# A change to a kernel

A Trainium2 kernel in raw Bass. Each change is traced through the code before it is run; then its result is given, and at the end why.

## The inputs

From the reference program:

~~~python
kernel_name = 'mk_dlrm_tower_d1_rec_r8_7ca2cd'
~~~

The reference program's inputs, by name, type and shape:

~~~text
dense_ctx: float32 [512, 16]
ids: int32 [512, 24]
tbl_0: float32 [1000, 16]
tbl_1: float32 [1000, 16]
tbl_2: float32 [1000, 16]
tbl_3: float32 [1000, 16]
tbl_4: float32 [125000, 16]
tbl_5: float32 [1250, 16]
tbl_6: float32 [1000, 16]
tbl_7: float32 [1000, 16]
tbl_8: float32 [1250, 16]
tbl_9: float32 [1250, 16]
tbl_10: float32 [1000, 16]
tbl_11: float32 [12500, 16]
tbl_12: float32 [12500, 16]
tbl_13: float32 [125000, 16]
tbl_14: float32 [1000, 16]
tbl_15: float32 [1000, 16]
tbl_16: float32 [12500, 16]
tbl_17: float32 [12500, 16]
tbl_18: float32 [1000, 16]
tbl_19: float32 [1000, 16]
tbl_20: float32 [125000, 16]
tbl_21: float32 [12500, 16]
tbl_22: float32 [1250, 16]
tbl_23: float32 [125000, 16]
W_top1: float32 [208, 512]
b_top1: float32 [512]
W_top2: float32 [512, 256]
b_top2: float32 [256]
W_top3: float32 [256, 1]
L0_rec_W0: float32 [576, 64]
L0_rec_W1: float32 [1536, 64]
L0_rec_W2: float32 [1536, 64]
~~~

## The kernel

This version passes the check below.

~~~python
from contextlib import ExitStack
import numpy as np
import concourse.bass as bass
from concourse import mybir
B, F, D = 512, 24, 16
H = 64
SIZES = [16] * 2 + [32] * 15
UNITS = len(SIZES)
STARTS = [sum(SIZES[:u]) for u in range(UNITS)]
LAST = UNITS - 1
ACT_STORES = {0: 2, 1: 3, 2: 4}
FIRST_STORES = 2
OWN_STORES = FIRST_STORES + len(ACT_STORES)
LATE = 2
UB = max(SIZES)
NS = UB // 2 * D
NU = 2 * NS
U, V, I, J = 8, 16, 3, 4
ROW = UB * I * D
COLS = B * F // 128
AXB, RXB, XCB = 4, 3, 6
GB = 8
FH = F // 2
GC = (FH + 1) * GB
M1, M2 = 512, 256
Q1, Q2 = M1 // 128, M2 // 128
BODY = STARTS[LAST]
def dlrm_tower(nc, table, ids, dense_t, w0a, w0b, w1, w2, wt1, bt1, wt2, bt2, wt3,
               sel, eye, mask, x0_rows, out):
    f32, i32 = mybir.dt.float32, mybir.dt.int32
    ALU, ACT, AX = mybir.AluOpType, mybir.ActivationFunctionType, mybir.AxisListType
    def products(u, jj, i):
        return 6 * u + 3 * jj + i + 1
    with ExitStack() as ctx:
        def sb(name, shape, dt=f32):
            return ctx.enter_context(nc.sbuf_tensor(name, shape, dt))
        def psum(name, shape):
            return ctx.enter_context(nc.psum_tensor(name, shape, f32))
        def sem(name):
            return ctx.enter_context(nc.semaphore(name))
        ids_sb = sb("ids_sb", [128, 2, COLS], i32)
        idx_sb = sb("idx_sb", [128, COLS], i32)
        w0a_sb = sb("w0a_sb", [128, I, H])
        w0b_sb = sb("w0b_sb", [128, I, H])
        w0_sb = sb("w0_sb", [128, I, H])
        w1_sb = sb("w1_sb", [128, I, J, H])
        w2_sb = sb("w2_sb", [128, FH, H])
        wt1a_sb = sb("wt1a_sb", [128, M1])
        wt1b_sb = sb("wt1b_sb", [H + D, M1])
        wt2_sb = sb("wt2_sb", [128, Q1, M2])
        wt3_sb = sb("wt3_sb", [128, Q2])
        bt1_sb = sb("bt1_sb", [128, Q1])
        bt2_sb = sb("bt2_sb", [128, Q2])
        sel_sb = sb("sel_sb", [128, J, 128])
        eye_sb = sb("eye_sb", [128, 128])
        mask_sb = sb("mask_sb", [128, GB])
        emb = sb("emb", [128, COLS, D])
        ax = sb("ax", [128, AXB, ROW])
        rx = sb("rx", [128, RXB, ROW])
        x0c = sb("x0c", [U * 4, XCB, GB, I, D])
        x0i = sb("x0i", [U * 4, I, GB, D])
        z1 = sb("z1", [128, 2, I, NU])
        x1_sb = sb("x1_sb", [128, 2, NS])
        z2 = sb("z2", [128, 2, 2, I, 2 * NU])
        x2_sb = sb("x2_sb", [128, NS])
        x2t = sb("x2t", [128, 2, 128])
        bd = sb("bd", [128, 2, 4, 2, FH + 1, GB])
        g_sb = sb("g_sb", [128, FH + 1, B])
        s1 = sb("s1", [128, B // 2])
        in_a = sb("in_a", [128, B])
        in_b = sb("in_b", [H + D, B])
        h1 = z2[:, 0, 0, 0:2].rearrange("p i n -> p (i n)").rearrange("p (q b) -> p q b", q=Q1)
        h2 = z2[:, 0, 0, 2].rearrange("p (q b) -> p q b", q=Q2)
        y_sb = sb("y_sb", [1, B])
        ring = psum("ring", [128, 4, 512])
        x1_ps = psum("x1_ps", [128, 512])
        x2_ps = psum("x2_ps", [128, 512])
        ps6 = psum("ps6", [128, 512])
        ps7 = psum("ps7", [128, 512])
        ids_in, mask_in, w0_in, consts_in, w1_in, w_in = (
            sem("ids_in"), sem("mask_in"), sem("w0_in"), sem("consts_in"), sem("w1_in"), sem("w_in"))
        idx_ready = sem("idx_ready")
        gathered = [sem("gathered_%d" % u) for u in range(UNITS)]
        stored = [sem("stored_%d" % u) for u in range(UNITS)]
        ax_in = [sem("ax_in_%d" % b) for b in range(AXB)]
        rx_in = [sem("rx_in_%d" % b) for b in range(RXB)]
        x0c_in = [sem("x0c_in_%d" % b) for b in range(XCB)]
        w0_ready = sem("w0_ready")
        z1_done, l1_done, x1_copied, s1_done = sem("z1_done"), sem("l1_done"), sem("x1_copied"), sem("s1_done")
        rep_done, z2_done, l2_done, x2_copied = sem("rep_done"), sem("z2_done"), sem("l2_done"), sem("x2_copied")
        x0_sorted, x0_turned, x2_turned, x2t_copied, bd_done = (
            sem("x0_sorted"), sem("x0_turned"), sem("x2_turned"), sem("x2t_copied"), sem("bd_done"))
        g_done, g_copied = sem("g_done"), sem("g_copied")
        in_ready_v = sem("in_ready_v")
        z3_done, z3_ready_v, z3_ready_a = sem("z3_done"), sem("z3_ready_v"), sem("z3_ready_a")
        h1_done, h1_ready_v, h1_ready_a = sem("h1_done"), sem("h1_ready_v"), sem("h1_ready_a")
        h2_done, h2_ready_v, h2_ready_a = sem("h2_done"), sem("h2_ready_v"), sem("h2_ready_a")
        y_done, y_ready, y_out = sem("y_done"), sem("y_ready"), sem("y_out")
        block = ctx.enter_context(nc.Block())
        def rows_of(u):
            m = SIZES[u] * I * D
            return x0_rows[u][0:V * m].rearrange("(v m) -> v m", m=m)
        def store(eng, u):
            n = SIZES[u]
            eng.wait_ge(gathered[u], 16 * I * n // 16)
            first = STARTS[u] * F // 128
            src = emb[:, first:first + I * n // 16].rearrange("p (h i) d -> p h (i d)", i=I)
            dst = rows_of(u).rearrange("(c h a) (b n) -> c (a b) h n", c=2, h=n // 16, b=n)
            eng.dma_start(dst[0], src).then_inc(stored[u], 16)
            eng.dma_start(dst[1][:, :, 0:2 * D], src[:, :, D:3 * D]).then_inc(stored[u], 16)
            eng.dma_start(dst[1][:, :, 2 * D:3 * D], src[:, :, 0:D]).then_inc(stored[u], 16)
        @block.sync
        def _(sp):
            def load(u):
                m = SIZES[u] * I * D
                rows = rows_of(u)
                sp.wait_ge(stored[u], 48)
                if u >= RXB:
                    sp.wait_ge(z1_done, u - RXB + 1)
                src = rows.rearrange("v (a n) -> v a n", a=1).to_broadcast([V, U, m])
                sp.dma_start(rx[:, u % RXB, 0:m], src).then_inc(rx_in[u % RXB], 16)
                if u >= AXB:
                    sp.wait_ge(z2_done, products(u - AXB, 1, I - 1))
                src = rows[0:U].rearrange("(a u) n -> a u n", a=1).to_broadcast([V, U, m])
                sp.dma_start(ax[:, u % AXB, 0:m], src).then_inc(ax_in[u % AXB], 16)
                if u >= XCB:
                    sp.wait_ge(x0_sorted, u - XCB + 1)
                q = SIZES[u] // GB
                sp.dma_start(x0c[0:q * U, u % XCB].rearrange("p b i d -> p (b i d)"),
                             rows[0:U].rearrange("u (q n) -> q u n", q=q)).then_inc(x0c_in[u % XCB], 16)
            sp.dma_start(ids_sb[:], ids).then_inc(ids_in, 16)
            sp.dma_start(w0a_sb[:], w0a).then_inc(w0_in, 16)
            sp.dma_start(w0b_sb[:], w0b).then_inc(w0_in, 16)
            sp.dma_start(mask_sb[:], mask).then_inc(mask_in, 16)
            sp.dma_start(sel_sb[:], sel).then_inc(consts_in, 16)
            sp.dma_start(eye_sb[:], eye).then_inc(consts_in, 16)
            sp.dma_start(w1_sb[:], w1).then_inc(w1_in, 16)
            for u in range(OWN_STORES):
                load(u)
            store(sp, OWN_STORES)
            for u in range(OWN_STORES, UNITS):
                if u + 1 < UNITS:
                    store(sp, u + 1)
                load(u)
            for dst, src in ((w2_sb, w2), (wt1a_sb, wt1[0:128]), (wt1b_sb, wt1[128:2 * H + H + D]),
                             (wt2_sb, wt2), (wt3_sb, wt3), (bt1_sb, bt1), (bt2_sb, bt2)):
                sp.dma_start(dst[:], src).then_inc(w_in, 16)
            sp.dma_start(in_b[H:H + D], dense_t).then_inc(w_in, 16)
            sp.wait_ge(y_ready, 2)
            sp.dma_start(out, y_sb[:]).then_inc(y_out, 16)
            sp.wait_ge(y_out, 16)
        @block.gpsimd
        def _(pool):
            pool.wait_ge(idx_ready, 1)
            for u in range(UNITS):
                first = STARTS[u] * F // 128
                for g in range(first, first + I * SIZES[u] // 16):
                    nc.gpsimd.indirect_dma_start(
                        out=emb[:, g, :], out_offset=None, in_=table[:, :],
                        in_offset=bass.IndirectOffsetOnAxis(ap=idx_sb[:, g:g + 1], axis=0),
                    ).then_inc(gathered[u], 16)
        @block.vector
        def _(dve):
            def layer1(u):
                n = SIZES[u]
                m = n * I * D
                dve.wait_ge(rx_in[u % RXB], 16 * (u // RXB + 1))
                dve.wait_ge(ax_in[u % AXB], 16 * (u // AXB + 1))
                if u >= 2:
                    dve.wait_ge(l1_done, u - 1)
                nc.vector.tensor_tensor(z1[:, u % 2, :, 0:n * D].rearrange("p i (b d) -> p i b d", d=D),
                                        ax[:, u % AXB, 0:m].rearrange("p (b i d) -> p i b d", i=I, d=D),
                                        rx[:, u % RXB, 0:m].rearrange("p (b i d) -> p i b d", i=I, d=D),
                                        ALU.mult).then_inc(z1_done, 1)
            def layer2(u, jj):
                n = SIZES[u]
                dve.wait_ge(rep_done, 2 * u + jj + 1)
                if jj == 0 and u >= 2:
                    dve.wait_ge(l2_done, u - 1)
                for i in range(I):
                    left = ax[:, u % AXB, 0:n * I * D].rearrange("p (b i d) -> p i b d", i=I, d=D)[:, i]
                    left = left.rearrange("p (a b) d -> p a b d", a=1).to_broadcast([128, 2, n, D])
                    nc.vector.tensor_tensor(
                        z2[:, u % 2, jj, i, 0:2 * n * D].rearrange("p (e s n) -> p e s n", e=2, s=2),
                        ring[:, 2 * jj:2 * jj + 2, 0:n * D].rearrange("p s (e n) -> p e s n", e=2),
                        left, ALU.mult).then_inc(z2_done, 1)
            def s1_by_sample(first, end):
                n = SIZES[first]
                at = slice(STARTS[first], STARTS[end - 1] + n)
                half = slice(at.start // 2, at.stop // 2)
                for s in range(2):
                    cp = nc.vector.tensor_copy(
                        in_a[0:H, at].rearrange("p (u s b) -> p u s b", s=2, b=n // 2)[:, :, s],
                        s1[s * H:(s + 1) * H, half].rearrange("p (u b) -> p u b", b=n // 2))
                return cp
            dve.wait_ge(ids_in, 16)
            nc.vector.tensor_tensor(idx_sb[:], ids_sb[:, 0], ids_sb[:, 1], ALU.add).then_inc(idx_ready, 1)
            dve.wait_ge(w0_in, 32)
            nc.vector.tensor_tensor(w0_sb[:], w0a_sb[:], w0b_sb[:], ALU.add).then_inc(w0_ready, 1)
            layer1(0)
            for u in range(UNITS):
                n = SIZES[u]
                layer2(u, 0)
                if LATE <= u < LAST:
                    layer1(u + 1)
                if u == LAST:
                    dve.wait_ge(s1_done, LAST)
                    s1_by_sample(0, SIZES.count(SIZES[0]))
                    s1_by_sample(SIZES.count(SIZES[0]), LAST)
                layer2(u, 1)
                if u < LATE:
                    layer1(u + 1)
                dve.wait_ge(x1_copied, u + 1)
                nc.vector.reduce_sum(s1[:, STARTS[u] // 2:(STARTS[u] + n) // 2],
                                     x1_sb[:, u % 2, 0:n // 2 * D].rearrange("p (b d) -> p b d", d=D), AX.X)\
                    .then_inc(s1_done, 1)
            for first, end, units in ((0, BODY, LAST), (BODY, B, UNITS)):
                dve.wait_ge(g_copied, units)
                nc.vector.tensor_copy(in_a[H:2 * H, first:end], g_sb[H:2 * H, FH, first:end]).then_inc(in_ready_v, 1)
                if first == 0:
                    dve.wait_ge(s1_done, UNITS)
                    s1_by_sample(LAST, UNITS)
            dve.wait_ge(z3_done, 1)
            nc.vector.tensor_copy(in_b[0:H, B // 2:B], x2_ps[H:2 * H, 0:B // 2]).then_inc(z3_ready_v, 1)
            for q in range(1, Q1, 2):
                dve.wait_ge(h1_done, q + 1)
                nc.vector.tensor_scalar(h1[:, q], ring[:, q], bt1_sb[:, q:q + 1], 0.0,
                                        ALU.add, ALU.max).then_inc(h1_ready_v, 1)
            dve.wait_ge(h2_done, 2)
            for c in range(2):
                at = slice(c * B // 2, (c + 1) * B // 2)
                nc.vector.tensor_scalar(h2[:, 1, at], x2_ps[:, at], bt2_sb[:, 1:2], 0.0, ALU.add, ALU.max)\
                    .then_inc(h2_ready_v, 1)
            for c, bank in enumerate((ps6, ps7)):
                dve.wait_ge(y_done, c + 1)
                nc.vector.tensor_copy(y_sb[:, c * B // 2:(c + 1) * B // 2], bank[c * H:c * H + 1, 0:B // 2])\
                    .then_inc(y_ready, 1)
        @block.tensor
        def _(pe):
            def main1(u):
                ns = SIZES[u] // 2 * D
                pe.wait_ge(z1_done, u + 1)
                if u >= 1:
                    pe.wait_ge(x1_copied, u)
                for i in range(I):
                    for s in range(2):
                        mm = nc.tensor.matmul(x1_ps[s * H:(s + 1) * H, 0:ns], w0_sb[:, i],
                                              z1[:, u % 2, i, s * ns:(s + 1) * ns], start=(i == 0), stop=(i == I - 1))
                mm.then_inc(l1_done, 1)
            def replicate(u, jj):
                ns = SIZES[u] // 2 * D
                pe.wait_ge(x1_copied, u + 1)
                if u >= 1:
                    pe.wait_ge(z2_done, products(u - 1, jj, I - 1))
                for e in range(2):
                    for s in range(2):
                        at = slice(s * H, (s + 1) * H)
                        mm = nc.tensor.matmul(ring[:, 2 * jj + s, e * ns:(e + 1) * ns], sel_sb[at, 2 * jj + e],
                                              x1_sb[at, u % 2, 0:ns], start=True, stop=True)
                mm.then_inc(rep_done, 1)
            def main2(u, jj):
                ns = SIZES[u] // 2 * D
                if jj == 0 and u >= 1:
                    pe.wait_ge(x2_copied, u)
                for i in range(I):
                    pe.wait_ge(z2_done, products(u, jj, i))
                    for e in range(2):
                        for s in range(2):
                            at = slice((2 * e + s) * ns, (2 * e + s + 1) * ns)
                            mm = nc.tensor.matmul(x2_ps[s * H:(s + 1) * H, 0:ns], w1_sb[:, i, 2 * jj + e],
                                                  z2[:, u % 2, jj, i, at], start=(jj == 0 and i == 0 and e == 0),
                                                  stop=(jj == 1 and i == I - 1 and e == 1))
                if jj == 1:
                    mm.then_inc(l2_done, 1)
            def x0_by_column(u):
                q = SIZES[u] // GB
                pe.wait_ge(x0_sorted, u + 1)
                if u >= 1:
                    pe.wait_ge(bd_done, u)
                for i in range(I):
                    mm = nc.tensor.matmul(ps6[:, 256 + i * 32:256 + i * 32 + q * U], x0i[0:q * U, i].rearrange("p b d -> p (b d)"),
                                          eye_sb[0:q * U, 0:q * U], start=True, stop=True)
                mm.then_inc(x0_turned, 1)
            def x2_by_column(u):
                pe.wait_ge(x2_copied, u + 1)
                for g in range(SIZES[u] // 16):
                    tp = nc.tensor.transpose(ps6[:, g * 128:(g + 1) * 128],
                                             x2_sb[:, g * 128:(g + 1) * 128], eye_sb[:])
                tp.then_inc(x2_turned, 1)
            def outer_sums(u):
                groups = SIZES[u] // 16
                pe.wait_ge(bd_done, u + 1)
                if u >= 1:
                    pe.wait_ge(g_copied, u)
                for s in range(2):
                    for g in range(groups):
                        q = s * groups + g
                        for c in range(2):
                            mm = nc.tensor.matmul(ps7[c * H:(c + 1) * H, q * GC:(q + 1) * GC],
                                                  x2t[:, g, s * H:(s + 1) * H],
                                                  bd[:, u % 2, q, c].rearrange("p k b -> p (k b)"),
                                                  start=True, stop=True)
                mm.then_inc(g_done, 1)
            def mlp_in_a(q, first, end):
                nc.tensor.matmul(ring[:, q, first:end], wt1a_sb[:, q * 128:(q + 1) * 128],
                                 in_a[:, first:end], start=(first == 0), stop=False)
            pe.wait_ge(consts_in, 32)
            pe.wait_ge(w0_ready, 1)
            main1(0)
            replicate(0, 0)
            replicate(0, 1)
            pe.wait_ge(w1_in, 16)
            for u in range(LAST):
                main2(u, 0)
                if u >= LATE:
                    main1(u + 1)
                if u >= 1:
                    outer_sums(u - 1)
                if u >= LATE:
                    replicate(u + 1, 0)
                main2(u, 1)
                if u >= LATE:
                    replicate(u + 1, 1)
                x0_by_column(u)
                x2_by_column(u)
                if u < LATE:
                    main1(u + 1)
                    replicate(u + 1, 0)
                    replicate(u + 1, 1)
            main2(LAST, 0)
            outer_sums(LAST - 1)
            main2(LAST, 1)
            x0_by_column(LAST)
            pe.wait_ge(w_in, 16 * 8)
            pe.wait_ge(in_ready_v, 1)
            mlp_in_a(0, 0, BODY)
            mlp_in_a(1, 0, BODY)
            x2_by_column(LAST)
            mlp_in_a(2, 0, BODY)
            outer_sums(LAST)
            mlp_in_a(3, 0, BODY)
            pe.wait_ge(g_copied, UNITS)
            for k in range(FH):
                for c, bank in enumerate((x1_ps, x2_ps)):
                    mm = nc.tensor.matmul(bank[c * H:(c + 1) * H, 0:B // 2], w2_sb[:, k],
                                          g_sb[:, k, c * B // 2:(c + 1) * B // 2],
                                          start=(k == 0), stop=(k == FH - 1))
            mm.then_inc(z3_done, 1)
            pe.wait_ge(in_ready_v, 2)
            for q in range(Q1):
                mlp_in_a(q, BODY, B)
            pe.wait_ge(z3_ready_a, 1)
            pe.wait_ge(z3_ready_v, 1)
            for q in range(Q1):
                nc.tensor.matmul(ring[:, q], wt1b_sb[:, q * 128:(q + 1) * 128], in_b[:], start=False, stop=True)\
                    .then_inc(h1_done, 1)
            for m, bank in enumerate((x1_ps, x2_ps)):
                for q in range(Q1):
                    if m == 0:
                        pe.wait_ge((h1_ready_a, h1_ready_v)[q % 2], q // 2 + 1)
                    mm = nc.tensor.matmul(bank[:], wt2_sb[:, q, m * 128:(m + 1) * 128], h1[:, q],
                                          start=(q == 0), stop=(q == Q1 - 1))
                mm.then_inc(h2_done, 1)
            pe.wait_ge(h2_ready_a, 1)
            for c, bank in enumerate((ps6, ps7)):
                nc.tensor.matmul(bank[c * H:c * H + 1, 0:B // 2], wt3_sb[:, 0:1], h2[:, 0, c * B // 2:(c + 1) * B // 2],
                                 start=True, stop=False)
            for c, bank in enumerate((ps6, ps7)):
                pe.wait_ge(h2_ready_v, c + 1)
                nc.tensor.matmul(bank[c * H:c * H + 1, 0:B // 2], wt3_sb[:, 1:2], h2[:, 1, c * B // 2:(c + 1) * B // 2],
                                 start=False, stop=True).then_inc(y_done, 1)
        @block.scalar
        def _(act):
            def copy(dst, src):
                return nc.scalar.activation(dst, src, ACT.Copy)
            def x1_copy(u):
                ns = SIZES[u] // 2 * D
                act.wait_ge(l1_done, u + 1)
                if u >= 2:
                    act.wait_ge(rep_done, 2 * (u - 1))
                    act.wait_ge(s1_done, u - 1)
                copy(x1_sb[:, u % 2, 0:ns], x1_ps[:, 0:ns]).then_inc(x1_copied, 1)
            def x2_copy(u):
                ns = SIZES[u] // 2 * D
                act.wait_ge(l2_done, u + 1)
                if u >= 1:
                    act.wait_ge(x2_turned, u)
                copy(x2_sb[:, 0:ns], x2_ps[:, 0:ns]).then_inc(x2_copied, 1)
            def x2t_copy(u):
                act.wait_ge(x2_turned, u + 1)
                if u >= 1:
                    act.wait_ge(g_done, u)
                m = SIZES[u] // 16 * 128
                copy(x2t[:].rearrange("p g c -> p (g c)")[:, 0:m], ps6[:, 0:m]).then_inc(x2t_copied, 1)
            def x0_sort(u):
                q = SIZES[u] // GB
                act.wait_ge(x0c_in[u % XCB], 16 * (u // XCB + 1))
                if u >= 1:
                    act.wait_ge(x0_turned, u)
                copy(x0i[0:q * U], x0c[0:q * U, u % XCB].rearrange("p b i d -> p i b d")).then_inc(x0_sorted, 1)
            def bd_build(u):
                q = SIZES[u] // GB
                act.wait_ge(x0_turned, u + 1)
                if u >= 2:
                    act.wait_ge(g_done, u - 1)
                src = ps6[:, 256:256 + I * 32].rearrange("p (i x) -> p i x", i=I)[:, :, 0:q * U]
                src = src.rearrange("p i (n w) -> p n i w", w=4)
                for b in range(GB):
                    dst = bd[:, u % 2, 0:q, :, 0:FH, b].rearrange("p q c (i w) -> p (q c) i w", w=4)
                    cp = nc.scalar.activation(dst, src, ACT.Copy, scale=mask_sb[:, b:b + 1])
                cp.then_inc(bd_done, 1)
            def g_copy(u):
                q = SIZES[u] // GB
                act.wait_ge(g_done, u + 1)
                copy(g_sb[:, :, STARTS[u]:STARTS[u] + SIZES[u]].rearrange("p k (q b) -> p q k b", b=GB),
                     ps7[:, 0:q * GC].rearrange("p (q k b) -> p q k b", q=q, b=GB)).then_inc(g_copied, 1)
            act.wait_ge(mask_in, 16)
            copy(bd[:, :, :, :, FH, :].rearrange("p a q c b -> p (a q c) b"),
                 mask_sb[:].rearrange("p (a b) -> p a b", a=1).to_broadcast([128, 16, GB]))
            for u in range(FIRST_STORES):
                store(act, u)
            x1_copy(0)
            for u in range(UNITS):
                if u in ACT_STORES:
                    store(act, ACT_STORES[u])
                if LATE <= u < LAST:
                    x1_copy(u + 1)
                if u >= 1:
                    g_copy(u - 1)
                x0_sort(u)
                x2_copy(u)
                x2t_copy(u)
                bd_build(u)
                if u < LATE:
                    x1_copy(u + 1)
            g_copy(LAST)
            act.wait_ge(z3_done, 1)
            copy(in_b[0:H, 0:B // 2], x1_ps[0:H, 0:B // 2]).then_inc(z3_ready_a, 1)
            act.wait_ge(w_in, 16 * 8)
            for q in range(0, Q1, 2):
                act.wait_ge(h1_done, q + 1)
                nc.scalar.activation(h1[:, q], ring[:, q], ACT.Relu, bias=bt1_sb[:, q:q + 1])\
                    .then_inc(h1_ready_a, 1)
            act.wait_ge(h2_done, 1)
            nc.scalar.activation(h2[:, 0], x1_ps[:], ACT.Relu, bias=bt2_sb[:, 0:1]).then_inc(h2_ready_a, 1)
def kernel(**inputs):
    import concourse.bacc as _bacc
    from concourse.bass_utils import run_bass_kernel_spmd as _run
    x = {k: np.asarray(v) for k, v in inputs.items()}
    tables = [x[f"tbl_{f}"] for f in range(F)]
    starts = np.cumsum([0] + [t.shape[0] for t in tables[:-1]]).astype(np.int32)
    ids_g = np.zeros((128, 2, COLS), np.int32)
    for u, n in enumerate(SIZES):
        for g in range(I * n // 16):
            col = STARTS[u] * F // 128 + g
            for a in range(128 // n):
                f = 8 * (g % I) + 128 // n * (g // I) + a
                ids_g[a * n:(a + 1) * n, 0, col] = x["ids"][STARTS[u]:STARTS[u] + n, f]
                ids_g[a * n:(a + 1) * n, 1, col] = starts[f]
    w0 = x["L0_rec_W0"].reshape(F, F, H)
    w0a = np.zeros((V, U, I, H), w0.dtype)
    w0b = np.zeros((V, U, I, H), w0.dtype)
    for v in range(V):
        for u in range(U):
            for i in range(I):
                f, h = 8 * i + u, 8 * ((i + v // 8) % I) + v % 8
                w0a[v, u, i] = w0[f, h]
                if v >= 8:
                    w0b[v, u, i] = w0[h, f]
    w1 = x["L0_rec_W1"].reshape(I, U, J, V, H).transpose(3, 1, 0, 2, 4).reshape(128, I, J, H)
    w2 = x["L0_rec_W2"].reshape(I, 2, 4, H, H).transpose(1, 3, 0, 2, 4).reshape(128, FH, H)
    sel = np.zeros((2, H, J, V, U), np.float32)
    for h in range(H):
        sel[:, h, h // V, h % V, :] = 1
    mask = np.zeros((128, GB), np.float32)
    for p in range(128):
        mask[p, p // D] = 1
    arrays = {
        "table": np.concatenate(tables, axis=0),
        "ids": ids_g,
        "dense_t": x["dense_ctx"].T,
        "w0a": w0a.reshape(128, I, H), "w0b": w0b.reshape(128, I, H), "w1": w1, "w2": w2,
        "wt1": x["W_top1"], "bt1": x["b_top1"].reshape(Q1, 128).T,
        "wt2": x["W_top2"].reshape(Q1, 128, M2).transpose(1, 0, 2), "bt2": x["b_top2"].reshape(Q2, 128).T,
        "wt3": x["W_top3"].reshape(Q2, 128).T,
        "sel": sel.reshape(128, J, 128), "eye": np.eye(128, dtype=np.float32), "mask": mask,
    }
    arrays = {k: np.ascontiguousarray(v) for k, v in arrays.items()}
    nc = _bacc.Bacc("TRN2", target_bir_lowering=False, num_devices=1)
    aps = {k: nc.dram_tensor(k, v.shape, mybir.dt.from_np(v.dtype), kind="ExternalInput").ap()
           for k, v in arrays.items()}
    out = nc.dram_tensor("y", (B, 1), mybir.dt.float32, kind="ExternalOutput").ap()
    x0_rows = nc.dram_tensor("x0_rows", (UNITS, V * ROW), mybir.dt.float32).ap()
    dlrm_tower(nc, x0_rows=x0_rows, out=out.rearrange("b o -> o b"), **aps)
    r = _run(nc, [arrays], core_ids=[0])
    return r.results[0]["y"]
~~~

## The check

Each version is built for the chip and then run in the instruction-level simulator with its race detector on. The run must end, and the outputs must be finite and agree with the reference within bounds. A version can fail by a data race, a semaphore race, a deadlock, NaN or inf, wrong values, a read of memory that it has not written, or a refusal by the build. The simulator fills memory that was never written with NaN and refuses most reads of bytes that still belong to an earlier tile.

## Change 1, to the kernel above

~~~diff
--- before.py
+++ after.py
@@ -8,10 +8,12 @@
 UNITS = len(SIZES)
 STARTS = [sum(SIZES[:u]) for u in range(UNITS)]
 LAST = UNITS - 1
-ACT_STORES = {0: 2, 1: 3, 2: 4}
+ACT_STORES = {0: 2, 1: 3, 2: 4, 3: 5}
 FIRST_STORES = 2
 OWN_STORES = FIRST_STORES + len(ACT_STORES)
 LATE = 2
+SWITCH = 5
+PIECES = [2] * 2 + [4] * 4 + [2] * 11
 UB = max(SIZES)
 NS = UB // 2 * D
 NU = 2 * NS
@@ -29,8 +31,10 @@
                sel, eye, mask, x0_rows, out):
     f32, i32 = mybir.dt.float32, mybir.dt.int32
     ALU, ACT, AX = mybir.AluOpType, mybir.ActivationFunctionType, mybir.AxisListType
-    def products(u, jj, i):
-        return 6 * u + 3 * jj + i + 1
+    def products(u, i):
+        return I * u + i + 1
+    def landed(u, buffers):
+        return 16 * sum(PIECES[w] for w in range(u % buffers, u + 1, buffers))
     with ExitStack() as ctx:
         def sb(name, shape, dt=f32):
             return ctx.enter_context(nc.sbuf_tensor(name, shape, dt))
@@ -51,17 +55,17 @@
         wt3_sb = sb("wt3_sb", [128, Q2])
         bt1_sb = sb("bt1_sb", [128, Q1])
         bt2_sb = sb("bt2_sb", [128, Q2])
-        sel_sb = sb("sel_sb", [128, J, 128])
+        sel_sb = sb("sel_sb", [128, 2, 128])
         eye_sb = sb("eye_sb", [128, 128])
         mask_sb = sb("mask_sb", [128, GB])
         emb = sb("emb", [128, COLS, D])
         ax = sb("ax", [128, AXB, ROW])
         rx = sb("rx", [128, RXB, ROW])
         x0c = sb("x0c", [U * 4, XCB, GB, I, D])
-        x0i = sb("x0i", [U * 4, I, GB, D])
+        x0i = sb("x0i", [I * 32, GB, D])
         z1 = sb("z1", [128, 2, I, NU])
         x1_sb = sb("x1_sb", [128, 2, NS])
-        z2 = sb("z2", [128, 2, 2, I, 2 * NU])
+        z2 = sb("z2", [128, 2, I, J * NU])
         x2_sb = sb("x2_sb", [128, NS])
         x2t = sb("x2t", [128, 2, 128])
         bd = sb("bd", [128, 2, 4, 2, FH + 1, GB])
@@ -69,8 +73,8 @@
         s1 = sb("s1", [128, B // 2])
         in_a = sb("in_a", [128, B])
         in_b = sb("in_b", [H + D, B])
-        h1 = z2[:, 0, 0, 0:2].rearrange("p i n -> p (i n)").rearrange("p (q b) -> p q b", q=Q1)
-        h2 = z2[:, 0, 0, 2].rearrange("p (q b) -> p q b", q=Q2)
+        h1 = z2[:, 0, 0].rearrange("p (q b) -> p q b", q=Q1)
+        h2 = z2[:, 0, 1, 0:Q2 * B].rearrange("p (q b) -> p q b", q=Q2)
         y_sb = sb("y_sb", [1, B])
         ring = psum("ring", [128, 4, 512])
         x1_ps = psum("x1_ps", [128, 512])
@@ -88,8 +92,8 @@
         w0_ready = sem("w0_ready")
         z1_done, l1_done, x1_copied, s1_done = sem("z1_done"), sem("l1_done"), sem("x1_copied"), sem("s1_done")
         rep_done, z2_done, l2_done, x2_copied = sem("rep_done"), sem("z2_done"), sem("l2_done"), sem("x2_copied")
-        x0_sorted, x0_turned, x2_turned, x2t_copied, bd_done = (
-            sem("x0_sorted"), sem("x0_turned"), sem("x2_turned"), sem("x2t_copied"), sem("bd_done"))
+        x0i_zeroed, x0_sorted, x0_turned, x2_turned, x2t_copied, bd_done = (
+            sem("x0i_zeroed"), sem("x0_sorted"), sem("x0_turned"), sem("x2_turned"), sem("x2t_copied"), sem("bd_done"))
         g_done, g_copied = sem("g_done"), sem("g_copied")
         in_ready_v = sem("in_ready_v")
         z3_done, z3_ready_v, z3_ready_a = sem("z3_done"), sem("z3_ready_v"), sem("z3_ready_a")
@@ -117,12 +121,16 @@
                 sp.wait_ge(stored[u], 48)
                 if u >= RXB:
                     sp.wait_ge(z1_done, u - RXB + 1)
-                src = rows.rearrange("v (a n) -> v a n", a=1).to_broadcast([V, U, m])
-                sp.dma_start(rx[:, u % RXB, 0:m], src).then_inc(rx_in[u % RXB], 16)
+                piece = m // PIECES[u]
+                parts = [slice(k * piece, (k + 1) * piece) for k in range(PIECES[u])]
+                for at in parts:
+                    src = rows[:, at].rearrange("v (a n) -> v a n", a=1).to_broadcast([V, U, piece])
+                    sp.dma_start(rx[:, u % RXB, at], src).then_inc(rx_in[u % RXB], 16)
                 if u >= AXB:
-                    sp.wait_ge(z2_done, products(u - AXB, 1, I - 1))
-                src = rows[0:U].rearrange("(a u) n -> a u n", a=1).to_broadcast([V, U, m])
-                sp.dma_start(ax[:, u % AXB, 0:m], src).then_inc(ax_in[u % AXB], 16)
+                    sp.wait_ge(z2_done, products(u - AXB, I - 1))
+                for at in parts:
+                    src = rows[0:U, at].rearrange("(a u) n -> a u n", a=1).to_broadcast([V, U, piece])
+                    sp.dma_start(ax[:, u % AXB, at], src).then_inc(ax_in[u % AXB], 16)
                 if u >= XCB:
                     sp.wait_ge(x0_sorted, u - XCB + 1)
                 q = SIZES[u] // GB
@@ -164,26 +172,26 @@
             def layer1(u):
                 n = SIZES[u]
                 m = n * I * D
-                dve.wait_ge(rx_in[u % RXB], 16 * (u // RXB + 1))
-                dve.wait_ge(ax_in[u % AXB], 16 * (u // AXB + 1))
+                dve.wait_ge(rx_in[u % RXB], landed(u, RXB))
+                dve.wait_ge(ax_in[u % AXB], landed(u, AXB))
                 if u >= 2:
                     dve.wait_ge(l1_done, u - 1)
                 nc.vector.tensor_tensor(z1[:, u % 2, :, 0:n * D].rearrange("p i (b d) -> p i b d", d=D),
                                         ax[:, u % AXB, 0:m].rearrange("p (b i d) -> p i b d", i=I, d=D),
                                         rx[:, u % RXB, 0:m].rearrange("p (b i d) -> p i b d", i=I, d=D),
                                         ALU.mult).then_inc(z1_done, 1)
-            def layer2(u, jj):
+            def layer2(u, i):
                 n = SIZES[u]
-                dve.wait_ge(rep_done, 2 * u + jj + 1)
-                if jj == 0 and u >= 2:
-                    dve.wait_ge(l2_done, u - 1)
-                for i in range(I):
-                    left = ax[:, u % AXB, 0:n * I * D].rearrange("p (b i d) -> p i b d", i=I, d=D)[:, i]
-                    left = left.rearrange("p (a b) d -> p a b d", a=1).to_broadcast([128, 2, n, D])
-                    nc.vector.tensor_tensor(
-                        z2[:, u % 2, jj, i, 0:2 * n * D].rearrange("p (e s n) -> p e s n", e=2, s=2),
-                        ring[:, 2 * jj:2 * jj + 2, 0:n * D].rearrange("p s (e n) -> p e s n", e=2),
-                        left, ALU.mult).then_inc(z2_done, 1)
+                if i == 0:
+                    dve.wait_ge(rep_done, u + 1)
+                    if u >= 2:
+                        dve.wait_ge(l2_done, u - 1)
+                left = ax[:, u % AXB, 0:n * I * D].rearrange("p (b i d) -> p i b d", i=I, d=D)[:, i]
+                left = left.rearrange("p (a b) d -> p a b d", a=1).to_broadcast([128, J, n, D])
+                right = ring[:].rearrange("p (s h) (j n) -> p (h j) s n", s=2, j=2)
+                nc.vector.tensor_tensor(
+                    z2[:, u % 2, i, 0:J * n * D].rearrange("p (j s n) -> p j s n", j=J, s=2),
+                    right[:, :, :, 0:n // 2 * D], left, ALU.mult).then_inc(z2_done, 1)
             def s1_by_sample(first, end):
                 n = SIZES[first]
                 at = slice(STARTS[first], STARTS[end - 1] + n)
@@ -201,15 +209,18 @@
             for u in range(UNITS):
                 n = SIZES[u]
                 layer2(u, 0)
-                if LATE <= u < LAST:
+                layer2(u, 1)
+                if LATE <= u <= SWITCH:
                     layer1(u + 1)
                 if u == LAST:
                     dve.wait_ge(s1_done, LAST)
                     s1_by_sample(0, SIZES.count(SIZES[0]))
                     s1_by_sample(SIZES.count(SIZES[0]), LAST)
-                layer2(u, 1)
+                layer2(u, 2)
                 if u < LATE:
                     layer1(u + 1)
+                if SWITCH <= u < LAST - 1:
+                    layer1(u + 2)
                 dve.wait_ge(x1_copied, u + 1)
                 nc.vector.reduce_sum(s1[:, STARTS[u] // 2:(STARTS[u] + n) // 2],
                                      x1_sb[:, u % 2, 0:n // 2 * D].rearrange("p (b d) -> p b d", d=D), AX.X)\
@@ -247,42 +258,40 @@
                         mm = nc.tensor.matmul(x1_ps[s * H:(s + 1) * H, 0:ns], w0_sb[:, i],
                                               z1[:, u % 2, i, s * ns:(s + 1) * ns], start=(i == 0), stop=(i == I - 1))
                 mm.then_inc(l1_done, 1)
-            def replicate(u, jj):
+            def replicate(u):
                 ns = SIZES[u] // 2 * D
                 pe.wait_ge(x1_copied, u + 1)
                 if u >= 1:
-                    pe.wait_ge(z2_done, products(u - 1, jj, I - 1))
-                for e in range(2):
+                    pe.wait_ge(z2_done, products(u - 1, I - 1))
+                for jj in range(2):
+                    for t in range(4):
+                        at = slice(t * 32, (t + 1) * 32)
+                        mm = nc.tensor.matmul(ring[:, t, jj * NS:jj * NS + ns], sel_sb[at, jj], x1_sb[at, u % 2, 0:ns],
+                                              start=True, stop=True)
+                mm.then_inc(rep_done, 1)
+            def main2(u, i):
+                ns = SIZES[u] // 2 * D
+                if i == 0 and u >= 1:
+                    pe.wait_ge(x2_copied, u)
+                pe.wait_ge(z2_done, products(u, i))
+                for j in range(J):
                     for s in range(2):
-                        at = slice(s * H, (s + 1) * H)
-                        mm = nc.tensor.matmul(ring[:, 2 * jj + s, e * ns:(e + 1) * ns], sel_sb[at, 2 * jj + e],
-                                              x1_sb[at, u % 2, 0:ns], start=True, stop=True)
-                mm.then_inc(rep_done, 1)
-            def main2(u, jj):
-                ns = SIZES[u] // 2 * D
-                if jj == 0 and u >= 1:
-                    pe.wait_ge(x2_copied, u)
-                for i in range(I):
-                    pe.wait_ge(z2_done, products(u, jj, i))
-                    for e in range(2):
-                        for s in range(2):
-                            at = slice((2 * e + s) * ns, (2 * e + s + 1) * ns)
-                            mm = nc.tensor.matmul(x2_ps[s * H:(s + 1) * H, 0:ns], w1_sb[:, i, 2 * jj + e],
-                                                  z2[:, u % 2, jj, i, at], start=(jj == 0 and i == 0 and e == 0),
-                                                  stop=(jj == 1 and i == I - 1 and e == 1))
-                if jj == 1:
+                        at = slice((2 * j + s) * ns, (2 * j + s + 1) * ns)
+                        mm = nc.tensor.matmul(x2_ps[s * H:(s + 1) * H, 0:ns], w1_sb[:, i, j], z2[:, u % 2, i, at],
+                                              start=(i == 0 and j == 0), stop=(i == I - 1 and j == J - 1))
+                if i == I - 1:
                     mm.then_inc(l2_done, 1)
             def x0_by_column(u):
-                q = SIZES[u] // GB
                 pe.wait_ge(x0_sorted, u + 1)
                 if u >= 1:
                     pe.wait_ge(bd_done, u)
-                for i in range(I):
-                    mm = nc.tensor.matmul(ps6[:, 256 + i * 32:256 + i * 32 + q * U], x0i[0:q * U, i].rearrange("p b d -> p (b d)"),
-                                          eye_sb[0:q * U, 0:q * U], start=True, stop=True)
+                mm = nc.tensor.matmul(ps6[:, 256:256 + I * 32], x0i[:].rearrange("p b d -> p (b d)"),
+                                      eye_sb[0:I * 32, 0:I * 32], start=True, stop=True)
                 mm.then_inc(x0_turned, 1)
-            def x2_by_column(u):
+            def x2_by_column(u, built):
                 pe.wait_ge(x2_copied, u + 1)
+                if built:
+                    pe.wait_ge(bd_done, built)
                 for g in range(SIZES[u] // 16):
                     tp = nc.tensor.transpose(ps6[:, g * 128:(g + 1) * 128],
                                              x2_sb[:, g * 128:(g + 1) * 128], eye_sb[:])
@@ -290,6 +299,7 @@
             def outer_sums(u):
                 groups = SIZES[u] // 16
                 pe.wait_ge(bd_done, u + 1)
+                pe.wait_ge(x2t_copied, u + 1)
                 if u >= 1:
                     pe.wait_ge(g_copied, u)
                 for s in range(2):
@@ -307,35 +317,34 @@
             pe.wait_ge(consts_in, 32)
             pe.wait_ge(w0_ready, 1)
             main1(0)
-            replicate(0, 0)
-            replicate(0, 1)
+            replicate(0)
             pe.wait_ge(w1_in, 16)
-            for u in range(LAST):
+            for u in range(UNITS):
+                if u > LATE:
+                    main2(u - 1, 2)
+                if SWITCH < u < LAST:
+                    main1(u + 1)
+                if u > LATE:
+                    x2_by_column(u - 1, u)
                 main2(u, 0)
-                if u >= LATE:
+                if u >= 1:
+                    outer_sums(u - 1)
+                main2(u, 1)
+                if LATE <= u <= SWITCH:
                     main1(u + 1)
-                if u >= 1:
-                    outer_sums(u - 1)
-                if u >= LATE:
-                    replicate(u + 1, 0)
-                main2(u, 1)
-                if u >= LATE:
-                    replicate(u + 1, 1)
                 x0_by_column(u)
-                x2_by_column(u)
                 if u < LATE:
+                    main2(u, 2)
+                    x2_by_column(u, u)
                     main1(u + 1)
-                    replicate(u + 1, 0)
-                    replicate(u + 1, 1)
-            main2(LAST, 0)
-            outer_sums(LAST - 1)
-            main2(LAST, 1)
-            x0_by_column(LAST)
+                if u < LAST:
+                    replicate(u + 1)
+            main2(LAST, 2)
             pe.wait_ge(w_in, 16 * 8)
             pe.wait_ge(in_ready_v, 1)
             mlp_in_a(0, 0, BODY)
             mlp_in_a(1, 0, BODY)
-            x2_by_column(LAST)
+            x2_by_column(LAST, UNITS)
             mlp_in_a(2, 0, BODY)
             outer_sums(LAST)
             mlp_in_a(3, 0, BODY)
@@ -377,7 +386,7 @@
                 ns = SIZES[u] // 2 * D
                 act.wait_ge(l1_done, u + 1)
                 if u >= 2:
-                    act.wait_ge(rep_done, 2 * (u - 1))
+                    act.wait_ge(rep_done, u - 1)
                     act.wait_ge(s1_done, u - 1)
                 copy(x1_sb[:, u % 2, 0:ns], x1_ps[:, 0:ns]).then_inc(x1_copied, 1)
             def x2_copy(u):
@@ -395,9 +404,13 @@
             def x0_sort(u):
                 q = SIZES[u] // GB
                 act.wait_ge(x0c_in[u % XCB], 16 * (u // XCB + 1))
+                if u == 0:
+                    act.wait_ge(x0i_zeroed, 1)
                 if u >= 1:
                     act.wait_ge(x0_turned, u)
-                copy(x0i[0:q * U], x0c[0:q * U, u % XCB].rearrange("p b i d -> p i b d")).then_inc(x0_sorted, 1)
+                for i in range(I):
+                    cp = copy(x0i[i * 32:i * 32 + q * U], x0c[0:q * U, u % XCB, :, i])
+                cp.then_inc(x0_sorted, 1)
             def bd_build(u):
                 q = SIZES[u] // GB
                 act.wait_ge(x0_turned, u + 1)
@@ -417,22 +430,33 @@
             act.wait_ge(mask_in, 16)
             copy(bd[:, :, :, :, FH, :].rearrange("p a q c b -> p (a q c) b"),
                  mask_sb[:].rearrange("p (a b) -> p a b", a=1).to_broadcast([128, 16, GB]))
+            act.wait_ge(consts_in, 32)
+            nc.scalar.activation(x0i[:].rearrange("p b d -> p (b d)"), eye_sb[0:I * 32], ACT.Copy,
+                                 scale=0.0).then_inc(x0i_zeroed, 1)
             for u in range(FIRST_STORES):
                 store(act, u)
             x1_copy(0)
             for u in range(UNITS):
                 if u in ACT_STORES:
                     store(act, ACT_STORES[u])
-                if LATE <= u < LAST:
+                if u > LATE:
+                    x2_copy(u - 1)
+                if SWITCH < u < LAST:
                     x1_copy(u + 1)
+                if u > LATE:
+                    x2t_copy(u - 1)
+                x0_sort(u)
                 if u >= 1:
                     g_copy(u - 1)
-                x0_sort(u)
-                x2_copy(u)
-                x2t_copy(u)
+                if LATE <= u <= SWITCH:
+                    x1_copy(u + 1)
+                if u < LATE:
+                    x2_copy(u)
+                    x2t_copy(u)
+                    x1_copy(u + 1)
                 bd_build(u)
-                if u < LATE:
-                    x1_copy(u + 1)
+            x2_copy(LAST)
+            x2t_copy(LAST)
             g_copy(LAST)
             act.wait_ge(z3_done, 1)
             copy(in_b[0:H, 0:B // 2], x1_ps[0:H, 0:B // 2]).then_inc(z3_ready_a, 1)
@@ -469,9 +493,10 @@
                     w0b[v, u, i] = w0[h, f]
     w1 = x["L0_rec_W1"].reshape(I, U, J, V, H).transpose(3, 1, 0, 2, 4).reshape(128, I, J, H)
     w2 = x["L0_rec_W2"].reshape(I, 2, 4, H, H).transpose(1, 3, 0, 2, 4).reshape(128, FH, H)
-    sel = np.zeros((2, H, J, V, U), np.float32)
-    for h in range(H):
-        sel[:, h, h // V, h % V, :] = 1
+    sel = np.zeros((4, 2, V, 2, V, U), np.float32)
+    for v in range(V):
+        for j in range(2):
+            sel[:, j, v, j, v, :] = 1
     mask = np.zeros((128, GB), np.float32)
     for p in range(128):
         mask[p, p // D] = 1
@@ -483,7 +508,7 @@
         "wt1": x["W_top1"], "bt1": x["b_top1"].reshape(Q1, 128).T,
         "wt2": x["W_top2"].reshape(Q1, 128, M2).transpose(1, 0, 2), "bt2": x["b_top2"].reshape(Q2, 128).T,
         "wt3": x["W_top3"].reshape(Q2, 128).T,
-        "sel": sel.reshape(128, J, 128), "eye": np.eye(128, dtype=np.float32), "mask": mask,
+        "sel": sel.reshape(128, 2, 128), "eye": np.eye(128, dtype=np.float32), "mask": mask,
     }
     arrays = {k: np.ascontiguousarray(v) for k, v in arrays.items()}
     nc = _bacc.Bacc("TRN2", target_bir_lowering=False, num_devices=1)
~~~

### Trace

1. The hunks in order.
 - Constants: `ACT_STORES` gains `3: 5`, so `OWN_STORES` = 6. `SWITCH` and `PIECES` (17 entries) are new.
 - `products(u, i)` = 3u+i+1; `landed` sums pieces.
 - Shapes: `sel_sb` [128,2,128], `x0i` [96,8,16], `z2` [128,2,3,2048]; `h1`/`h2` views; new semaphore `x0i_zeroed`.
 - `load`: `rx` and `ax` arrive in 2 or 4 DMAs.
 - Vector: `layer2` per i reads all four `ring` banks; `layer1` order changes at `SWITCH`.
 - Tensor: `replicate` uses 32-row tiles, `main2` is per i, `x0_by_column` is one matmul, `x2_by_column` takes `built`, `outer_sums` waits `x2t_copied`, and the loop is skewed.
 - Scalar: `x0i` zeroing, three sort copies, skewed loop.
 - Host: `sel` rebuilt.

2. Piece loads. m is 768 for u=0,1 and 1536 otherwise, so pieces are 384, 384 (u=2..5) and 768 elements; all divide exactly. Can a wait be met by the wrong increments? For `rx_in[0]`, u=0 needs 32, u=3 needs 32+64=96, u=6 needs 128. Unit 3's DMAs follow `sp.wait_ge(z1_done, u - RXB + 1)` = 1, which follows layer1(0)'s wait for 32. Each wait asks for the full total, so the partial counts that the Trainium skill warns about for DMAs sharing a semaphore cannot satisfy it. `ax_in` likewise: load(4) waits `products(0, 2)` = 3, the last product reading ax slot 0. Closed.

3. Stores. SP runs load(0) to load(5), then store(6). load(5) waits stored[5], issued by Scalar at the top of u=3. Reaching it needs Scalar's u=2: x1_copy(3) wants main1(3), hence load(3), whose store(3) is issued at Scalar u=1. load(4) needs store(4), issued at Scalar u=2. Nothing before Scalar u=3 needs load(5). Units 0 to 16 are each stored once.

4. `replicate`. x1_sb partition is s*64+j*16+v, so tile t=2s+h holds j=2h and 2h+1. Host `sel[:, j, v, j, v, :]` picks row (jj,v) into columns v*8+u. Thus `ring[:, t, jj*NS:...]` holds half s, j=2h+jj, and NS=256 makes two regions per 512-element bank. Do different row tiles meet in one bank? Bank index is t, the row tile itself, so never. Starts 0/32/64/96 are legal. The second `start=True` in a bank clears bits only, and no accumulation is open there.

5. `layer2`. In `"p (s h) (j n) -> p (h j) s n"`, h steps 512 and j steps 256, so (h j) is one dim of step 256, count 4; s steps 1024. That leaves three free dims. left is [128,4,n,16] with step 0 over J, also three. The output is contiguous: 4*32*16 = 2048, the row size of z2. One PSUM input, one SBUF input. `main2` reads (2j+s)*ns, the same layout, against `w1_sb[:, i, j]`. Values agree.

6. Ring and z2 reuse. replicate(u+1) waits z2_done 3u+3, the last reader of ring. layer2(u,0) waits l2_done u-1, so main2(u-2,2) has finished with z2[u%2]. h1 takes z2[:,0,0] (4*512) and h2 z2[:,0,1,0:1024]; LAST=16 uses slot 0, but h1 is written after `h1_done`, which PE raises after main2(16,2). The skill says matmuls complete in program order. Closed.

7. `layer1` coverage: 0 first, 1 and 2 at u=0,1, 3..6 at u=2..5, 7..16 at u=5..14. Tensor main1: 0, then 1,2; 3..6; 7..16 at u=6..15. Scalar x1_copy matches. At u=5 layer1(7) waits l1_done 6, main1(5), issued in PE trip 4. At u=6 layer1(8) waits l1_done 7, main1(6), in PE trip 5; its rx load waits z1_done 6 and its ax load z2_done 15, both already produced. No cycle.

8. `x0i`. Units 0 and 1 sort only 16 of each 32 rows; does the 96-row matmul read unwritten rows? Scalar first writes all 96 rows as 0.0*eye, after `consts_in` 32, and x0_sort(0) waits `x0i_zeroed`. The rest stay zero and finite. Sort destinations start at 0, 32, 64 with at most 32 rows. Only the third copy increments, but the skill gives Scalar as strict FIFO, so the first two precede it. Reuse waits `x0_turned`. Output ps6[c, 256+32i+r] is the column bd_build reads.

9. ps6 shared by PE and Scalar. Trip 0: x0_by_column(0), main2(0,2), x2_by_column(0,0) with no bd wait. Does bd_build(0) read ps6 then? On Scalar it follows x2t_copy(0), which waits x2_turned 1, so no. In trip 1 x0_by_column waits bd_done 1, and bd_build(1) again follows x2t_copy(1). Trip 3: x2_by_column(2,3) waits bd_done 3, after bd_build(2)'s reads. x0_by_column(3) waits x0_sorted 4, and Scalar issues x2t_copy(2) before x0_sort(3), so that read is over. The x0 columns survive a later transpose start, which clears bits and not data.

10. Skewed chain, middle trip u=6. PE: main2(5,2); main1(7) needs z1_done 8 and x1_copied 7 (Scalar trip 5); x2_by_column(5,6); main2(6,0) needs x2_copied 6; outer_sums(5) needs bd_done 6, x2t_copied 6, g_copied 5 (trip 5). Scalar: x2_copy(5), x1_copy(7) needs l1_done 8, rep_done 6, s1_done 6 (reduce(5), wanting only x1_copied 6), then x2t_copy(5), x0_sort(6), g_copy(5), bd_build(6). replicate(7) needs x1_copied 8, before any later wait. Every wait points backward.

11. The accumulation in x2_ps now spans replicate(u+1) and main1(u+2). Those write ring and x1_ps, other banks, so its bits survive; main2(u+1,0) restarts it only after x2_copied u+1. bd[u%2] is rebuilt after g_done u-1 and x2t after g_done u. Closed.

12. Last trip. PE 16: main2(15,2), x2_by_column(15,16), main2(16,0), outer_sums(15), main2(16,1), x0_by_column(16), then main2(16,2). in_ready_v 1 needs g_copied 16, Scalar trip 16. mlp_in_a writes ring after z2_done 51, the last ring read. Scalar then does x2_copy(16) on l2_done 17; x2_by_column(16,17) has bd_done 17 from trip 16; x2t_copy(16), outer_sums(16), g_copy(16) follow in order.

13. SBUF: z2 is unchanged at 12288 elements, and sel and x0i shrink per partition. No space risk.

14. No fault found. The riskiest new access is the one ps6 bank under the skewed order; `pe.wait_ge(bd_done, built)` and the place of x2t_copy(u-1) before x0_sort(u) close it. The 32-row tiles are closed by `ring[:, t, ...]`. What remains is whether the builder accepts the merged `(h j)` view, whose steps do merge. The forecast is a pass.

Verdict before the run: it passes the check (chance of passing: 88 in 100).

### Result

The version passed the check. It also gave the right result on a Trainium2 chip.

## Why change 1 passed

A near version failed with a data race:

~~~text
RaceCondition: Single-core race (core 0)
WRITE(x2t) without proper synchronization with prior op READ(x2t) which is PE instruction #153, but this WRITE is only synchronized with PE instructions through #143.
Prior Instruction I-974 :  PE Matmult out=[dt.float32@ps7_set+32768:[[512, 64], [1, 104]]] in=[dt.float32@bd_set+104:[[1664, 128], [1, 104]], dt.float32@x2t_set:[[256, 128], [1, 64]]] start_tensor_calc=True stop_tensor_calc=True tile_size=(128, 64) tile_position=(0, 64) 
[cut]
~~~

From that version to this one:

~~~diff
--- before.py
+++ after.py
@@ -300,4 +300,5 @@
                 groups = SIZES[u] // 16
                 pe.wait_ge(bd_done, u + 1)
+                pe.wait_ge(x2t_copied, u + 1)
                 if u >= 1:
                     pe.wait_ge(g_copied, u)
~~~

The most fragile place is the `x2t` handover. In the kernel before the change, Scalar ran `x2t_copy(u)` before `bd_build(u)`, so `pe.wait_ge(bd_done, u + 1)` also covered `x2t`: the Trainium skill makes Scalar strict FIFO. The new order moves `x2t_copy(u)` to trip u+1 for u >= `LATE` (past the loop for `LAST`), after `bd_build(u)` of trip u. `bd_done` then says nothing about `x2t`. `pe.wait_ge(x2t_copied, u + 1)` restores the order. In the other direction, `act.wait_ge(g_done, u)` holds the copy until the previous unit's sums are done.

The near version lacks only that wait. Counting Tensor matmuls from 1 gives 133 by the end of trip 2; `main2(2, 2)` ends at 141 and the two transposes of unit 2 at 143. That is where `x2_turned`, the copy's wait, stops. `main2(3, 0)` takes 144 to 151, so 152 and 153 are the first two matmuls of `outer_sums(2)`. Instruction #153 is s=0, g=0, c=1, which matches `bd_set+104`, slot 0. It could read `x2t` before unit 2's copy wrote it. The deciding rule comes from the code and the message: a wait covers only what precedes its increment.

The trace in hindsight. Step 11 is false in one detail: the accumulation in x2_ps does not span `main1(u+2)`. Trip u+1 issues `main2(u, 2)`, which ends the accumulation, before `main1(u+2)`. What lies between is `outer_sums(u-1)`, `main1(u+1)` for u from `LATE` to `SWITCH`, `x0_by_column(u)` and `replicate(u+1)`; these write ps7, x1_ps, ps6 and ring, so the step's conclusion that the bits survive still holds. Step 10 comes nearest to deciding it: it lists "x2t_copied 6" among the waits of outer_sums(5) and places x2t_copy(5) ahead of bd_build(6). It does not say that `bd_done` stopped covering `x2t`, and step 14 ranks ps6 as the riskiest place instead. Step 11 closes only the rewrite of `x2t` after `g_done`. The pass settles step 14's open doubt, a guess about whether the builder accepts the merged `(h j)` view, and the chip run also gave the right result.

To carry over. When a reordering moves a producer behind the instruction whose semaphore used to cover it, check every consumer that waited on that semaphore for a wait that still covers the moved producer.
